# A change to a kernel

A Trainium2 kernel in raw Bass. Each change is traced through the code before it is run; then its result is given, and at the end why.

## The inputs

From the reference program:

~~~python
kernel_name = 'mk_gnn_ffn_d1_gnn_r8_6ff0ff'
~~~

The reference program's inputs, by name, type and shape:

~~~text
x: float32 [6250, 512]
src: int32 [100000]
dst: int32 [100000]
edge_attr_8: float32 [100000, 8]
L0_gnn_W: float32 [512, 512]
L0_gnn_b: float32 [512]
L0_gnn_w_att_src: float32 [8, 64]
L0_gnn_w_att_dst: float32 [8, 64]
L0_ffn_Wa: float32 [3, 160, 160]
L0_ffn_ba: float32 [3, 160]
L0_ffn_Ws: float32 [3, 160, 160]
L0_ffn_bs: float32 [3, 160]
~~~

## The kernel

This version passes the check below. Parts that the changes do not touch are left out, as marked.

~~~python
from contextlib import ExitStack
import concourse.bass as bass
import numpy as np
from concourse import mybir
F32 = mybir.dt.float32
I32 = mybir.dt.int32
BF16 = mybir.dt.bfloat16
ALU = mybir.AluOpType
ACT = mybir.ActivationFunctionType
AX = mybir.AxisListType.X
P = 128
N, D, HEADS, E = 6250, 512, 8, 100000
HD = D // HEADS
SLOPE = 0.2
EPS = 1e-5
NODE_TILES = -(-N // P)
NODES = NODE_TILES * P
ROWS = NODES + P
NOWHERE = NODES
DC = D // P
HALF = D // 2 + HEADS // 2
ROW = 2 * HALF
GROUP = 7
GROUP_EDGES = P * GROUP
GROUPS = -(-E // GROUP_EDGES)
EDGE_TILES = GROUPS * GROUP
SLOTS = 6
EARLY_GROUPS = 2
# ... lines 29 to 37 stand in the diff
SAFE_WIDTH = 64.0
GE = 160
REM = GE - P
RESULT, CARRY_OUT = 100, 101
NIB_A, NIB_B, OP_ADD_IN, OP_SUB_IN = 0, 1, 35, 36
X_OP_ADD, X_OP_SUB = 105, 106
OPS_AT = 16
PAIRS = OPS_AT + 18
COMBOS = [(0, 0), (0, 1), (1, 0), (1, 1)]
# ... lines 47 to 52 stand in the diff
    return rows.rearrange("p (a w) -> p a w", a=2)[:, :, 0:D // 2].rearrange("p a (h d) -> p a h d", d=HD)
def row_halves(rows):
    return rows.rearrange("p (a w) -> p a w", a=2)[:, :, 0:D // 2]
def row_heads(rows):
    return rows.rearrange("p (a w) -> p a w", a=2)[:, :, D // 2:HALF]
def rows_heads(rows):
    return rows.rearrange("p k (a w) -> p k a w", a=2)[:, :, :, D // 2:HALF]
def by_half(heads):
    return heads.rearrange("p (a h) -> p a h", a=2)
def tiles_by_half(heads):
    return heads.rearrange("p k (a h) -> p k a h", a=2)
def wide(values):
# ... lines 65 to 96 left out
def gather_group(pool, t, keep, g, freed=None):
    for j in range(GROUP):
# ... lines 99 to 103 left out
        ).then_inc(keep["s_g"][g % SLOTS], 16)
def project(nc, top, banks, t, keep):
    with ExitStack() as ctx:
        def sb(name, shape, dt=F32):
            return ctx.enter_context(nc.sbuf_tensor(name, shape, dt))
# ... lines 109 to 116 stand in the diff
        w1_rest = late_slot[:, 5 * P:10 * P].rearrange("p (u m) -> p u m", m=P)
        w1_half = late_slot[:, 10 * P:25 * P].bitcast(BF16).rearrange("p (i u m) -> p i u m", i=6, m=P)
        w1_part = [w1_half[:, i, :, :] for i in range(3)]
        w1_sum = [w1_half[:, 3 + i, :, :] for i in range(2)]
        w1_pick = sb("w1_pick", [PAIRS, 3])
        eps = keep["eps"]
        bias = sb("bias", [P, D])
# ... lines 124 to 126 left out
        xT = sb("xT", [P, X, DC, P])
        less_mean = sb("less_mean", [P, X, 1])
        spare = sb("spare", [P, D])
        squares = sb("squares", [P, X, 1])
# ... lines 131 to 137 stand in the diff
        steps = sb("steps", [P, GROUPS - 1])
        over = sb("over", [P, GROUPS])
        least = sb("least", [P, GROUPS])
        spread = sb("spread", [P, SPREAD])
# ... lines 142 to 150 left out
        bases = keep["bases"]
# ... lines 152 to 155 left out
        s_part, s_zero, s_eps = sem("part_set"), sem("zeros_set"), sem("eps_set")
        s_ztab = sem("zeros_stored")
        s_x = [sem(f"x_loaded{i}") for i in range(X)]
        s_xT = [sem(f"xT_loaded{i}") for i in range(X)]
        s_out = [sem(f"hrow_stored{i}") for i in range(R)]
# ... lines 161 to 163 left out
        gathered, s_g = keep["gathered"], keep["s_g"]
        def filled(n, slots):
            return 16 * (n // slots + 1)
        with nc.Block() as block:
            @block.sync
            def _(sp):
# ... lines 170 to 179 left out
                def store_parts(b):
                    sp.wait_ge(d["split"], 5 * (b + 1))
                    rows = t["shifts"][b * BATCH * P:(b + 1) * BATCH * P, :]
# ... lines 183 to 228 left out
                for b in range(NODE_TILES // BATCH - 2, NODE_TILES // BATCH):
                    sp.wait_ge(s_ptab[b % 2], filled(b, 2))
            @block.gpsimd
            def _(pool):
# ... lines 233 to 238 stand in the diff
                        pool.wait_ge(d["esrc"], n - 1)
                        pool.wait_ge(d["edst"], n - 1)
                    pool.wait_ge(d["row"], n + 1)
# ... lines 242 to 251 left out
            def _(dve):
# ... lines 253 to 255 left out
                def scale(n):
# ... lines 257 to 264 left out
                def leaky(n):
                    dve.wait_ge(d["leak"], n + 1)
                    values = row_halves(hrow[:, n % R, :])
# ... lines 268 to 277 left out
                def split(b):
                    whole = keep["edst"][:, b * BATCH * HEADS:(b + 1) * BATCH * HEADS].rearrange("p (n h) -> p n h", h=HEADS)
                    hi, mid, lo = (parts3[:, b % 2, :, i, :] for i in range(3))
                    left = rest[:, b % 2, :, :]
                    dve.wait_ge(d["edst"], (b + 1) * BATCH)
                    if b >= 2:
                        dve.wait_ge(s_ptab[b % 2], filled(b - 2, 2))
                    nc.vector.tensor_copy(hi, whole).then_inc(d["split"], 1)
                    dve.wait_ge(d["split"], 5 * b + 1)
                    nc.vector.tensor_tensor(left, whole, hi, ALU.subtract).then_inc(d["split"], 1)
                    dve.wait_ge(d["split"], 5 * b + 2)
                    nc.vector.tensor_copy(mid, left).then_inc(d["split"], 1)
                    dve.wait_ge(d["split"], 5 * b + 3)
                    nc.vector.tensor_tensor(left, left, mid, ALU.subtract).then_inc(d["split"], 1)
                    dve.wait_ge(d["split"], 5 * b + 4)
                    nc.vector.tensor_copy(lo, left).then_inc(d["split"], 1)
                chained = 0
                def chain(ins):
                    nonlocal chained
                    chained += 1
                    ins.then_inc(d["chain"], 1)
                def after_chain():
                    dve.wait_ge(d["chain"], chained)
                def edges(step):
                    at = 2 * HEADS
# ... lines 303 to 318 left out
                    elif step == 4:
# ... lines 320 to 325 left out
                        chain(nc.vector.tensor_tensor(over[:, 0:GROUPS - 1], over[:, 0:GROUPS - 1], steps[:, :],
                                                      ALU.subtract))
                    elif step == 5:
                        after_chain()
# ... lines 330 to 335 stand in the diff
                                                      None, ALU.add))
                def highest_of(first, last):
                    return esrc[:, first:last, :, :].rearrange("p n s h -> p (s h) n")
                for c in range(DC):
                    dve.wait_ge(d["mean"], 1)
                    nc.vector.tensor_tensor(wc[:, c, :], wt[:, c, :], ps_mean[:, :], ALU.subtract).then_inc(d["wc"], 1)
# ... lines 342 to 378 left out
                chain(nc.vector.tensor_reduce(keep["general"][:, :], excess[:, :], AX, ALU.max))
# ... lines 380 to 400 left out
            def _(pe):
# ... lines 402 to 423 left out
            def _(act):
                def measure(n):
                    act.wait_ge(s_x[n % X], filled(n, X))
                    nc.scalar.activation(spare[:, :], xt[:, n % X, :], ACT.Copy, scale=-1.0 / D,
                                         accum_out=less_mean[:, n % X, :]).then_inc(d["centre"], 1)
                    act.wait_ge(d["centre"], n + 1)
                    nc.scalar.activation(spare[:, :], xt[:, n % X, :], ACT.Square, bias=less_mean[:, n % X, :],
                                         accum_out=squares[:, n % X, :]).then_inc(d["squares"], 1)
                    act.wait_ge(d["squares"], n + 1)
                    if n >= X:
                        act.wait_ge(d["rstd"], n - X + 1)
                    nc.scalar.activation(std[:, n % X, :], squares[:, n % X, :], ACT.Sqrt, bias=eps[:, 0:1],
                                         scale=1.0 / D).then_inc(d["std"], 1)
# ... lines 437 to 455 left out
def attend_any(nc, top, banks, t, keep, branch_semaphores):
    with ExitStack() as ctx:
        def sb(name, shape, dt=F32):
            return ctx.enter_context(nc.sbuf_tensor(name, shape, dt))
        def sem(name):
            branch_semaphores.append(top.enter_context(nc.semaphore(name)))
            return branch_semaphores[-1]
        before = sb("before", [P, P])
# ... lines 464 to 496 left out
        s_src, s_dst, s_dc, s_put = sem("src_idx_set"), sem("dst_idx_set"), sem("dcol_set"), sem("put_idx_set")
# ... lines 498 to 501 left out
        done = {k: sem("any_" + k) for k in names}
        chain = "same earlier n_earlier put_f score e tile_max coef".split()
        s_chain = sem("any_chain")
        s_scaled = sem("any_scaled")
        with nc.Block() as block:
# ... lines 507 to 621 left out
            def _(act):
# ... lines 623 to 626 left out
            def _(pe):
# ... lines 628 to 641 left out
def attend_windows(nc, top, psum, t, keep, branch_semaphores):
    with ExitStack() as ctx:
        def sb(name, shape, dt=F32):
            return ctx.enter_context(nc.sbuf_tensor(name, shape, dt))
        def sem(name):
            return branch_semaphores.pop() if branch_semaphores else top.enter_context(nc.semaphore(name))
# ... lines 648 to 650 left out
        Q = 3
        PARTS = 3 * HEADS
        gathered, s_g = keep["gathered"], keep["s_g"]
# ... lines 654 to 662 left out
        summed = sb("summed", [P, Q, ROW])
        carried = sb("carried", [P, GROUPS - 1])
        ident16 = sb("w_ident16", [P, P], BF16)
# ... lines 666 to 671 stand in the diff
        s_put = [sem(f"w_stored{i}") for i in range(Q)]
        s_win = [sem(f"w_window_loaded{i}") for i in range(M)]
        names = ("member member_t memberT edge_dst at_dst raised shift score leaky diff ex coef msg sums evac").split()
        d = {k: sem("w_" + k) for k in names}
# ... lines 676 to 684 left out
        def stage(g, do):
            if 0 <= g < GROUPS:
                do(g)
        with nc.Block() as block:
            @block.sync
            def _(sp):
# ... lines 691 to 697 left out
                def store(g):
                    base = base_of(g)
                    if g >= 1:
                        sp.wait_ge(s_put[(g - 1) % Q], 16 * ((g - 1) // Q + 1))
                    sp.wait_ge(d["evac"], g + 1)
                    sp.dma_start(t["agg"][bass.ds(base, P), :], summed[:, g % Q, :]).then_inc(s_put[g % Q], 16)
# ... lines 704 to 709 stand in the diff
            def _(pool):
                for g in range(EARLY_GROUPS, GROUPS):
# ... lines 712 to 714 left out
            def _(dve):
# ... lines 716 to 749 left out
                def messages(g):
# ... lines 751 to 757 left out
                    for j in range(GROUP):
                        values = row_values(gathered[:, s, j, :])
# ... lines 760 to 765 stand in the diff
                dve.wait_ge(s_no_kept, 1)
                for u in rounds(5, 0):
                    stage(u, scores)
# ... lines 769 to 774 stand in the diff
                    pe.wait_ge(d["member"], g + 1)
                    if g >= 1:
# ... lines 777 to 817 left out
            def _(act):
# ... lines 819 to 830 left out
                def evacuate(g):
                    act.wait_ge(d["sums"], GROUP * (g + 1))
# ... lines 833 to 871 stand in the diff
        active2 = sb("active2", [P, F, C])
        featsT = sb("featsT", [PAIRS, 2, C * P], BF16)
        h1 = sb("h1", [P, 5, C * P])
        h2 = sb("h2", [P, 5, C * P])
        outsT = sb("outsT", [P, C * P])
        v3 = sb("v3", [P, C, 8])
        added = sb("added", [P, C, 3])
        subbed = sb("subbed", [P, C, 3])
        value = sb("value", [P, C, 3])
# ... lines 881 to 883 left out
        hot = sb("hot", [P, C, 2, 16])
        carry = sb("carry", [P, C])
        layer = banks[0:5]
# ... lines 887 to 899 stand in the diff
        def tiles(c):
            return min(c * C, NODE_TILES)
        def rounds(lead, drain):
            return range(-lead, ALL + drain)
# ... lines 904 to 909 stand in the diff
                def load_x(c, k):
# ... lines 911 to 923 stand in the diff
                    sp.wait_ge(d["tail"], TAIL_STEPS * (c + 1))
                    if k == C:
                        sp.dma_start(t["out"][c * C * P:(c + 1) * C * P, :].rearrange("(k p) n -> p k n", p=P),
                                     res[:, c % R, :, :]).then_inc(s_out[c % R], 16)
                    else:
# ... lines 929 to 936 stand in the diff
            @block.gpsimd
            def _(pool):
                def add_x(c, k):
# ... lines 940 to 953 stand in the diff
                    pool.wait_ge(d["choose"], done + 2)
                    nc.gpsimd.tensor_tensor(both[:, 0:k, 1], both[:, 0:k, 0], add, ALU.mult).then_inc(d["choose"], 1)
                    pool.wait_ge(d["choose"], done + 3)
                    nc.gpsimd.tensor_tensor(picks[:, c % F, 0:k, 1], both[:, 0:k, 0], both[:, 0:k, 1], ALU.subtract
                                            ).then_inc(d["choose"], 1)
                    pool.wait_ge(d["choose"], done + 4)
                    nc.gpsimd.tensor_tensor(active[:, c % F, 0:k], picks[:, c % F, 0:k, 0], picks[:, c % F, 0:k, 1],
                                            ALU.add).then_inc(d["choose"], 1)
                    pool.wait_ge(d["choose"], done + 5)
                    nc.gpsimd.tensor_tensor(active2[:, c % F, 0:k], active[:, c % F, 0:k], active[:, c % F, 0:k],
# ... lines 964 to 970 stand in the diff
                    act.wait_ge(d["mean_var"], tiles(c + 1))
                    if c >= 2:
                        act.wait_ge(d["rstd"], c - 1)
                    nc.scalar.activation(std[:, c % 2, 0:k], mean_var[:, c % 2, 0:k, 1], ACT.Sqrt, bias=eps[:, 0:1]
                                         ).then_inc(d["std"], 1)
                def normal(c, k):
                    act.wait_ge(d["affine"], 2 * (c + 1))
                    if c >= 2:
                        act.wait_ge(d["hits"], tiles(c - 1))
# ... lines 980 to 986 stand in the diff
                    act.wait_ge(d["affine"], 2 * (c + 1))
# ... lines 988 to 994 stand in the diff
                    act.wait_ge(d["feats_t"], c + 1)
                    if c >= 2:
                        act.wait_ge(d["mm1"], 5 * (c - 1))
                    nc.scalar.activation(featsT[:, c % 2, 0:k * P], feats_t[0:PAIRS, 0:k * P], ACT.Copy
                                         ).then_inc(d["featsT"], 1)
# ... lines 1000 to 1012 left out
                def keep_outs(c, k):
                    act.wait_ge(d["wide"], c + 1)
                    nc.scalar.activation(outsT[:, 0:k * P], y3[:, 0:k * P], ACT.Copy).then_inc(d["outsT"], 1)
                nc.scalar.activation(ident16[:, :], keep["ident"][:, :], ACT.Copy).then_inc(s_i16, 1)
                for c in rounds(2, 1):
# ... lines 1018 to 1027 stand in the diff
                def transpose(c, k):
                    pe.wait_ge(d["ops"], 5 * (c + 1))
                    pe.wait_ge(d["nibbles"], tiles(c + 1))
# ... lines 1031 to 1050 left out
                def layer2_tiles(c, k):
                    w = k * P
                    for g in range(4):
                        part = slice(REM * g, REM * (g + 1))
# ... lines 1055 to 1057 left out
                    for g in range(4):
                        part = slice(REM * g, REM * (g + 1))
# ... lines 1060 to 1062 left out
                def layer3_wide(c, k):
# ... lines 1064 to 1070 left out
                    nc.tensor.matmul(y3[0:32, 0:w], w3[:, 4, :], h2[:, 4, 0:w], start=False, stop=True
                                     ).then_inc(d["wide"], 1)
                def layer3_fold(c, k):
                    pe.wait_ge(d["outsT"], c + 1)
                    for j in range(k):
# ... lines 1076 to 1082 stand in the diff
                    if c < ALL:
                        layer1(c, size(c), (0, 1, 2, 3))
                    stage(c - 1, layer3_wide)
                    if c < ALL:
                        layer1(c, size(c), (4,))
                    stage(c + 1, transpose)
                    stage(c, layer2_wide)
                    stage(c - 1, layer3_fold)
                    stage(c, layer2_tiles)
            @block.vector
# ... lines 1093 to 1113 stand in the diff
                    for j in range(k):
                        nc.vector.bn_aggr(mean_var[:, c % 2, j, :], stats[:, j, :]).then_inc(d["mean_var"], 1)
                def affine(c, k):
                    dve.wait_ge(d["std"], c + 1)
                    if c >= 2:
                        dve.wait_ge(d["y"], tiles(c - 1))
                        dve.wait_ge(d["res"], tiles(c - 1))
                    nc.vector.reciprocal(rstd[:, c % 2, 0:k], std[:, c % 2, 0:k]).then_inc(d["rstd"], 1)
                    dve.wait_ge(d["rstd"], c + 1)
                    nc.vector.scalar_tensor_tensor(offset[:, c % 2, 0:k], mean_var[:, c % 2, 0:k, 0], -1.0,
# ... lines 1124 to 1169 stand in the diff
                    dve.wait_ge(d["y3"], c + 1)
                    nc.vector.tensor_tensor(v3[:, 0:k, :], y3[:, 0:8 * k].rearrange("p (k o) -> p k o", o=8),
                                            b3[:, :].unsqueeze(1).to_broadcast([P, k, 8]), ALU.add
                                            ).then_inc(d["tail"], 1)
# ... lines 1174 to 1187 left out
                    nc.vector.tensor_scalar_add(shifted[:, 0:k, :], clipped[:, 0:k, :], ROUNDER).then_inc(d["tail"], 1)
                    dve.wait_ge(d["tail"], done + 6)
                    nc.vector.tensor_scalar_add(rounded[:, 0:k, :], shifted[:, 0:k, :], -ROUNDER).then_inc(d["tail"], 1)
                    dve.wait_ge(d["tail"], done + 7)
                    dve.wait_ge(d["res"], tiles(c + 1))
# ... lines 1193 to 1198 left out
                    for j in range(k):
                        place = res[:, c % R, j, 128:160]
                        dve.wait_ge(d["hot"], tiles(c) + j + 1)
                        nc.vector.scalar_tensor_tensor(place, hot[:, j, :, :].rearrange("p a b -> p (a b)"),
                                                       active2[:, c % F, j:j + 1], place, ALU.mult, ALU.add
                                                       ).then_inc(d["placed"], 1)
# ... lines 1205 to 1221 stand in the diff
    "x": (NODES, D), "xT": (NODE_TILES, P, DC, P), "wt": (D, D), "bias": (P, D), "w_both": (P, 2, D), "ident": (P, P),
    "first_dst": (P, GROUPS),
    "src": (P, GROUPS, GROUP), "dst": (P, GROUPS, GROUP), "node_no": (P, P), "dist": (P, EDGE_TILES, HEADS), "before": (P, P),
    "w1": (PAIRS, 5, P), "w1_pick": (PAIRS, 3), "w2": (P, 13, P), "w3": (P, 5, 32), "fold": (P, 8), "b2": (P, 5), "b3": (P, 8),
    "countdown": (P, 64), "digits": (P, 2, 16),
}
def program(nc, t):
    with ExitStack() as top:
        def sb(name, shape, dt=F32):
            return top.enter_context(nc.sbuf_tensor("k_" + name, shape, dt))
        keep = {
# ... lines 1233 to 1236 left out
            "bases": sb("bases", [P, GROUPS]),
            "bases_int": sb("bases_int", [1, GROUPS], I32),
            "eps": sb("eps", [P, 1]),
# ... lines 1240 to 1242 left out
            "fold": sb("fold", [P, 8]),
            "b2": sb("b2", [P, 5]),
# ... lines 1245 to 1250 stand in the diff
            "general": sb("general", [P, 1], I32),
            "ident": top.enter_context(nc.sbuf_tensor("ident", [P, P], F32)),
            "edst": top.enter_context(nc.sbuf_tensor("edst", [P, NODE_TILES * HEADS], F32)),
        }
        psum = top.enter_context(nc.psum_tensor("bank", [P, 8, 512], F32))
        banks = [psum[:, i, :] for i in range(8)]
        t["h"] = nc.dram_tensor("table_h", (ROWS, ROW), F32).ap()
        t["agg"] = nc.dram_tensor("table_agg", (ROWS, ROW), F32).ap()
# ... lines 1259 to 1274 stand in the diff
    a["x"] = np.zeros((NODES, D), np.float32)
    a["x"][:N] = x
    a["wt"] = L0_gnn_W.T
# ... lines 1278 to 1301 left out
    for g, (net, pos) in enumerate(COMBOS):
        w, b = nets[net]
        last = slice(REM * g, REM * (g + 1))
        for part in range(3):
            rows = [(4 * part + pos, w[0][:, NIB_A]), (4 * part + 2 + pos, w[0][:, NIB_B]), (12 + part, b[0])]
            for i in range(3):
                at = OPS_AT + 6 * i + 2 * part
# ... lines 1309 to 1320 left out
        for out, row in outs:
# ... lines 1322 to 1325 left out
    a["countdown"] = np.broadcast_to(np.tile(16.0 - np.arange(16), 4).astype(np.float32), (P, 64))
# ... lines 1327 to 1335 left out
    for name, shape in SHAPES.items():
# ... lines 1337 to 1342 left out
~~~

## The check

Each version is built for the chip and then run in the instruction-level simulator with its race detector on. The run must end, and the outputs must be finite and agree with the reference within bounds. A version can fail by a data race, a semaphore race, a deadlock, NaN or inf, wrong values, a read of memory that it has not written, or a refusal by the build. The simulator fills memory that was never written with NaN and refuses most reads of bytes that still belong to an earlier tile.

## Change 1, to the kernel above

~~~diff
--- before.py
+++ after.py
@@ -29,9 +29,13 @@
 EARLY_TILES = 40
 BATCH = 7
 DIST_PIECES = 8
-MEASURES = 5
+MEASURES = 6
+AHEAD = 2
+READY = 60
+FRONT_ROUND = 68
+FRONT_STEP = 12
 SPREAD = 2 * HEADS + MEASURES
-SPREAD_DONE = 19
+SPREAD_DONE = 20
 TINY = 1e-30
 FAR = 1 << 20
 LOWEST = -3e38
@@ -47,6 +51,8 @@
 OUTS = 6
 CHUNK = 4
 CHUNKS = NODE_TILES // CHUNK
+X_SLOTS, AGG_SLOTS, OUT_SLOTS = 4, 2, 4
+HEAD = 112
 CHOOSE_STEPS = 6
 TAIL_STEPS = 9
 def row_values(rows):
@@ -109,8 +115,7 @@
         def sem(name):
             return top.enter_context(nc.semaphore(name))
         X, R, B = 4, 6, 4
-        wt = sb("wt", [P, DC, D])
-        wc = sb("wc", [P, DC, D])
+        wt, wc = (keep["x_ahead"][:, i, :, :] for i in range(2))
         part = sb("part", [P, P])
         late_slot = keep["gathered"][0:PAIRS, SLOTS - 1, :, :].rearrange("p j w -> p (j w)")
         w1_raw = late_slot[:, 0:5 * P].rearrange("p (u m) -> p u m", m=P)
@@ -131,7 +136,7 @@
         std = sb("std", [P, X, 1])
         rstd = sb("rstd", [P, X, 1])
         hrow = sb("hrow", [P, R, ROW])
-        prod = sb("prod", [P, 2, 2, D])
+        prod = keep["agg_ahead"][:, :, 0:D].rearrange("p (s w) d -> p s w d", s=2)
         esrc = sb("esrc", [P, NODE_TILES, 2, HEADS])
         parts3 = sb("parts3", [P, 2, BATCH, 3, HEADS], BF16)
         rest = sb("parts_rest", [P, 2, BATCH, HEADS])
@@ -233,6 +238,9 @@
                 nc.gpsimd.memset(part[:, :], 1.0 / D).then_inc(s_part, 1)
                 nc.gpsimd.memset(eps[:, :], EPS).then_inc(s_eps, 1)
                 nc.gpsimd.memset(zeros[:, :], 0.0).then_inc(s_zero, 1)
+                nc.gpsimd.memset(keep["feats"][:, :, :, 12:15], 1.0).then_inc(s_zero, 1)
+                nc.gpsimd.memset(keep["feats"][:, :, :, 15:16], 0.0).then_inc(s_zero, 1)
+                pool.wait_ge(s_zero, 3)
                 pool.wait_ge(s_both, 16)
                 for n in range(NODE_TILES):
                     if n >= 2:
@@ -330,6 +338,8 @@
                         chain(nc.vector.tensor_reduce(spread[:, at + 4:at + 5], over[:, 0:GROUPS - 1], AX, ALU.max))
                         chain(nc.vector.tensor_scalar(spread[:, at:at + 1], spread[:, at:at + 1], -float(P - 1), None,
                                                       ALU.add))
+                        chain(nc.vector.tensor_scalar(spread[:, at + 5:at + 6], bases[:, READY + 1:READY + 2], -1.0,
+                                                      float(AHEAD * CHUNK * P), ALU.mult, ALU.add))
                         chain(nc.vector.tensor_scalar(spread[:, at + 1:at + 2], spread[:, at + 1:at + 2], -1.0, None,
                                                       ALU.mult))
                         chain(nc.vector.tensor_scalar(spread[:, at + 2:at + 3], spread[:, at + 2:at + 3], -float(P),
@@ -666,6 +676,12 @@
         member_t = psum[:, 4, :].bitcast(BF16)
         coef = psum[:, 6, 0:GROUP * HEADS]
         node_no = psum[:, 6, GROUP * HEADS:GROUP * HEADS + P]
+        rsum = sb("rsum_ahead", [P, CHUNK, HEADS])
+        spare = feature_spare(sb)
+        x, agg, y = keep["x_ahead"], keep["agg_ahead"], keep["y"]
+        wsum, stats, mean_var, std = keep["wsum"], keep["stats"], keep["mean_var"], keep["std"]
+        rstd, more, offset = keep["rstd"], keep["more"], keep["offset"]
+        fin = keep["d"]
         s_no_kept = sem("node_no_kept")
         s_carried, s_i16 = sem("carried_set"), sem("w_ident16_set")
         s_pool_on = sem("w_pool_went_on")
@@ -704,6 +720,18 @@
                 for u in rounds(6, 2):
                     stage(u + 6, load_window)
                     stage(u - 2, store)
+                    for c in range(AHEAD):
+                        rows = slice(c * CHUNK * P, (c + 1) * CHUNK * P)
+                        if u == 20 + c:
+                            sp.dma_start(x[:, c, :, :], t["x"][rows, :].rearrange("(k p) n -> p k n", p=P)
+                                         ).then_inc(keep["s_x"][c], 16)
+                        if u == READY + 3 + FRONT_STEP * c:
+                            if c == 0:
+                                sp.wait_ge(s_put[READY % Q], 16 * (READY // Q + 1))
+                            else:
+                                sp.wait_ge(fin["x1"], CHUNK * c)
+                            sp.dma_start(agg[:, :, :], t["agg"][rows, :].rearrange("(k p) n -> p k n", p=P)
+                                         ).then_inc(keep["s_agg"][c], 16)
                 for g in range(GROUPS - Q, GROUPS):
                     sp.wait_ge(s_put[g % Q], 16 * (g // Q + 1))
             @block.gpsimd
@@ -760,6 +788,46 @@
                         nc.vector.tensor_tensor(
                             values, values, by_half(coef[:, j * HEADS:(j + 1) * HEADS]).unsqueeze(3)
                             .to_broadcast([P, 2, HEADS // 2, HD]), ALU.mult).then_inc(d["msg"], 1)
+                def add_row(c, j):
+                    n = c * CHUNK + j
+                    if j == 0:
+                        dve.wait_ge(keep["s_agg"][c], 16)
+                        dve.wait_ge(keep["s_x"][c], 16)
+                        nc.vector.tensor_scalar_max(tiles_by_half(wsum[:, :, :]), rows_heads(agg[:, :, :]), TINY
+                                                    ).then_inc(fin["wsum"], 1)
+                        dve.wait_ge(fin["wsum"], c + 1)
+                        nc.vector.reciprocal(rsum[:, :, :], wsum[:, :, :]).then_inc(fin["rsum"], 1)
+                        dve.wait_ge(fin["rsum"], c + 1)
+                    values = row_values(agg[:, j, :])
+                    nc.vector.tensor_tensor(values, values, by_half(rsum[:, j, :]).unsqueeze(3)
+                                            .to_broadcast([P, 2, HEADS // 2, HD]), ALU.mult).then_inc(fin["scaled"], 1)
+                    dve.wait_ge(fin["scaled"], n + 1)
+                    row = x[:, c, j, :].rearrange("p (a w) -> p a w", a=2)
+                    nc.vector.tensor_tensor(row, row, row_halves(agg[:, j, :]), ALU.add).then_inc(fin["x1"], 1)
+                    dve.wait_ge(fin["x1"], n + 1)
+                    nc.vector.bn_stats(stats[:, j, :], x[:, c, j, :]).then_inc(fin["stats"], 1)
+                def measure(c):
+                    dve.wait_ge(fin["stats"], (c + 1) * CHUNK)
+                    for j in range(CHUNK):
+                        nc.vector.bn_aggr(mean_var[:, c, j, :], stats[:, j, :]).then_inc(fin["mean_var"], 1)
+                def affine(c):
+                    dve.wait_ge(fin["std"], c + 1)
+                    nc.vector.reciprocal(rstd[:, c, :], std[:, c, :]).then_inc(fin["rstd"], 1)
+                    dve.wait_ge(fin["rstd"], c + 1)
+                    nc.vector.scalar_tensor_tensor(offset[:, c, :], mean_var[:, c, :, 0], -1.0, rstd[:, c, :],
+                                                   ALU.mult, ALU.mult).then_inc(fin["affine"], 1)
+                    nc.vector.tensor_scalar_add(more[:, c, :], rstd[:, c, :], 1.0).then_inc(fin["affine"], 1)
+                def front(u):
+                    for c in range(AHEAD):
+                        step = u - FRONT_ROUND - FRONT_STEP * c
+                        if step in (0, 1, 2, 3):
+                            add_row(c, step)
+                        if step == 4:
+                            measure(c)
+                        if step == 7:
+                            affine(c)
+                        if step == 10:
+                            make_features(nc, dve, keep, spare, c, CHUNK)
                 nc.vector.tensor_copy(node_no, keep["node_no"][:, :]).then_inc(s_no_kept, 1)
                 nc.vector.scalar_tensor_tensor(carried[:, :], keep["bases"][:, 0:GROUPS - 1], keep["node_col"][:, 0:1],
                                                keep["bases"][:, 1:], ALU.add, ALU.is_equal).then_inc(s_carried, 1)
@@ -769,6 +837,7 @@
                     stage(u + 1, look_up)
                     stage(u + 5, make_member)
                     stage(u, messages)
+                    front(u)
             @block.tensor
             def _(pe):
                 def transpose(g):
@@ -833,39 +902,94 @@
                     if g >= Q:
                         act.wait_ge(s_put[g % Q], 16 * (g // Q))
                     copy(summed[:, g % Q, :].rearrange("p (a w) -> p a w", a=2), sums_of(g)).then_inc(d["evac"], 1)
+                def front(u):
+                    for c in range(AHEAD):
+                        step = u - FRONT_ROUND - FRONT_STEP * c
+                        if step == 5:
+                            act.wait_ge(fin["mean_var"], (c + 1) * CHUNK)
+                            nc.scalar.activation(std[:, c, :], mean_var[:, c, :, 1], ACT.Sqrt, bias=keep["eps"][:, 0:1]
+                                                 ).then_inc(fin["std"], 1)
+                        if step == 8:
+                            act.wait_ge(fin["affine"], 2 * (c + 1))
+                            for j in range(CHUNK):
+                                nc.scalar.activation(y[:, c, j, :], x[:, c, j, 0:HEAD], ACT.Identity,
+                                                     bias=offset[:, c, j:j + 1], scale=rstd[:, c, j:j + 1]
+                                                     ).then_inc(fin["y"], 1)
                 copy(ident16[:, :], keep["ident"][:, :]).then_inc(s_i16, 1)
                 for u in rounds(5, 2):
                     stage(u, exps)
                     stage(u - 2, evacuate)
                     stage(u + 4, turn_member)
-def finish(nc, top, banks, t, keep):
+                    front(u)
+def feature_spare(sb):
+    return {"hits": sb("hits", [P, CHUNK, 64]), "best": sb("best", [P, CHUNK, 4]), "first": sb("first", [P, CHUNK, 4]),
+            "ops_rest": sb("ops_rest", [P, CHUNK, 2])}
+def make_features(nc, dve, keep, spare, c, k):
+    y, feats, flags, countdown, d = (keep[n] for n in ("y", "feats", "flags", "countdown", "d"))
+    hits, best, first, ops_rest = (spare[n] for n in ("hits", "best", "first", "ops_rest"))
+    s = c % 2
+    dve.wait_ge(d["y"], tiles_to(c + 1))
+    if c >= 2:
+        dve.wait_ge(d["feats_t"], c - 1)
+    def ops(part):
+        return feats[:, s, 0:k, OPS_AT:].rearrange("p k (i w o) -> p k i w o", i=3, w=3)[:, :, part]
+    def spread(in_):
+        return in_.unsqueeze(2).to_broadcast([P, k, 3, 2])
+    codes = y[:, s, 0:k, X_OP_ADD:X_OP_SUB + 1]
+    nc.vector.tensor_copy(ops(0), spread(codes)).then_inc(d["ops"], 1)
+    for j in range(k):
+        nc.vector.scalar_tensor_tensor(hits[:, j, :], y[:, s, j, 16:80], 0.5, countdown[:, :],
+                                       ALU.is_gt, ALU.mult).then_inc(d["hits"], 1)
+    dve.wait_ge(d["ops"], 5 * c + 1)
+    nc.vector.tensor_tensor(ops_rest[:, 0:k, :], codes, ops(0)[:, :, 0, :], ALU.subtract
+                            ).then_inc(d["ops"], 1)
+    if c >= 2:
+        dve.wait_ge(d["choose"], CHOOSE_STEPS * (c - 1))
+    nc.vector.tensor_scalar(flags[:, c % 2, 0:k, :], y[:, s, 0:k, 0:3], 0.5, None, ALU.is_gt
+                            ).then_inc(d["flags"], 1)
+    dve.wait_ge(d["ops"], 5 * c + 2)
+    nc.vector.tensor_copy(ops(1), spread(ops_rest[:, 0:k, :])).then_inc(d["ops"], 1)
+    dve.wait_ge(d["hits"], tiles_to(c + 1))
+    nc.vector.tensor_reduce(best[:, 0:k, :], hits[:, 0:k, :].rearrange("p k (f j) -> p k f j", j=16),
+                            AX, ALU.max).then_inc(d["best"], 1)
+    dve.wait_ge(d["ops"], 5 * c + 3)
+    nc.vector.tensor_tensor(ops_rest[:, 0:k, :], ops_rest[:, 0:k, :], ops(1)[:, :, 0, :],
+                            ALU.subtract).then_inc(d["ops"], 1)
+    dve.wait_ge(d["best"], 2 * c + 1)
+    nc.vector.tensor_scalar(first[:, 0:k, :], best[:, 0:k, :], -1.0, 16.0, ALU.mult, ALU.add
+                            ).then_inc(d["best"], 1)
+    dve.wait_ge(d["ops"], 5 * c + 4)
+    nc.vector.tensor_copy(ops(2), spread(ops_rest[:, 0:k, :])).then_inc(d["ops"], 1)
+    dve.wait_ge(d["best"], 2 * c + 2)
+    for j in range(k):
+        nc.vector.scalar_tensor_tensor(
+            feats[:, s, j, 0:12].rearrange("p (w f) -> p w f", w=3),
+            best[:, j, :].unsqueeze(1).to_broadcast([P, 3, 4]), 0.0,
+            first[:, j, :].unsqueeze(1).to_broadcast([P, 3, 4]), ALU.is_gt, ALU.mult
+        ).then_inc(d["nibbles"], 1)
+def tiles_to(c):
+    return min(c * CHUNK, NODE_TILES)
+def finish(nc, banks, t, keep, done):
     with ExitStack() as ctx:
         def sb(name, shape, dt=F32):
-            return ctx.enter_context(nc.sbuf_tensor(name, shape, dt))
-        def sem(name):
-            return top.enter_context(nc.semaphore(name))
-        C, X, A, R, F = CHUNK, 4, 2, 4, 3
-        HEAD = 112
+            return ctx.enter_context(nc.sbuf_tensor(f"{name}_after_{done}", shape, dt))
+        C, X, A, R, F = CHUNK, X_SLOTS, AGG_SLOTS, OUT_SLOTS, 3
         w1, w2, w3, b2, b3 = keep["w1"], keep["w2"], keep["w3"], keep["b2"], keep["b3"]
         countdown, digits, eps, fold = keep["countdown"], keep["digits"], keep["eps"], keep["fold"]
-        x = sb("x_in", [P, X, C, D])
-        agg = sb("agg_in", [P, A, C, ROW])
-        y = sb("y", [P, 2, C, HEAD])
+        x_late = sb("x_late", [P, X - AHEAD, C, D])
+        agg = [keep["agg_ahead"], sb("agg_late", [P, C, ROW])]
+        y = keep["y"]
         res = sb("res", [P, R, C, D])
-        wsum = sb("wsum", [P, C, HEADS])
-        stats = sb("fstats", [P, C, 6])
-        mean_var = sb("fmean_var", [P, 2, C, 2])
-        std = sb("fstd", [P, 2, C])
-        rstd = sb("frstd", [P, 2, C])
-        more = sb("more", [P, 2, C])
-        offset = sb("offset", [P, 2, C])
-        hits = sb("hits", [P, C, 64])
-        best = sb("best", [P, C, 4])
-        first = sb("first", [P, C, 4])
-        feats = sb("feats", [P, 2, C, PAIRS], BF16)
-        ops_rest = sb("ops_rest", [P, C, 2])
+        wsum = keep["wsum"]
+        stats = keep["stats"]
+        mean_var = keep["mean_var"]
+        std = keep["std"]
+        rstd = keep["rstd"]
+        more = keep["more"]
+        offset = keep["offset"]
+        feats = keep["feats"]
         ident16 = sb("fident16", [P, P], BF16)
-        flags = sb("flags", [P, C, 3])
+        flags = keep["flags"]
         both = sb("both", [P, C, 2])
         picks = sb("picks", [P, F, C, 2])
         active = sb("active", [P, F, C])
@@ -887,13 +1011,10 @@
         rsum = banks[5][:, 0:C * HEADS].rearrange("p (k h) -> p k h", h=HEADS)
         feats_t = banks[6][:, :].bitcast(BF16)
         y3 = banks[7]
-        s_ones, s_i16 = sem("feats_ones_set"), sem("fin_ident16_set")
-        s_x = [sem(f"chunk_x_loaded{i}") for i in range(X)]
-        s_agg = [sem(f"chunk_agg_loaded{i}") for i in range(A)]
-        s_out = [sem(f"out_stored{i}") for i in range(R)]
-        names = ("wsum rsum scaled x1 stats mean_var std rstd affine y res ops nibbles best hits flags choose "
-                 "feats_t featsT mm1 h1 mm2 h2 wide outsT y3 tail hot placed").split()
-        d = {k: sem("fin_" + k) for k in names}
+        s_i16, s_x, s_agg, s_out, d = (keep[n] for n in ("s_i16", "s_x", "s_agg", "s_out", "d"))
+        spare = feature_spare(sb)
+        def x(c):
+            return keep["x_ahead"][:, c % X, :, :] if c % X < AHEAD else x_late[:, c % X - AHEAD, :, :]
         ALL = CHUNKS + 1
         def size(c):
             return C if c < CHUNKS else NODE_TILES - CHUNKS * C
@@ -904,6 +1025,9 @@
         def stage(c, do):
             if 0 <= c < ALL:
                 do(c, size(c))
+        def front(c, do):
+            if done <= c < ALL:
+                do(c, size(c))
         with nc.Block() as block:
             @block.sync
             def _(sp):
@@ -911,13 +1035,13 @@
                     if c >= X:
                         sp.wait_ge(d["res"], tiles(c - X + 1))
                     rows = slice(c * C * P, (c * C + k) * P)
-                    sp.dma_start(x[:, c % X, 0:k, :], t["x"][rows, :].rearrange("(k p) n -> p k n", p=P)
+                    sp.dma_start(x(c)[:, 0:k, :], t["x"][rows, :].rearrange("(k p) n -> p k n", p=P)
                                  ).then_inc(s_x[c % X], 16)
                 def load_agg(c, k):
                     if c >= A:
                         sp.wait_ge(d["x1"], tiles(c - A + 1))
                     rows = slice(c * C * P, (c * C + k) * P)
-                    sp.dma_start(agg[:, c % A, 0:k, :], t["agg"][rows, :].rearrange("(k p) n -> p k n", p=P)
+                    sp.dma_start(agg[c % A][:, 0:k, :], t["agg"][rows, :].rearrange("(k p) n -> p k n", p=P)
                                  ).then_inc(s_agg[c % A], 16)
                 def store(c, k):
                     sp.wait_ge(d["placed"], tiles(c + 1))
@@ -929,8 +1053,8 @@
                         rows = N - c * C * P
                         sp.dma_start(t["out"][N - rows:N, :], res[0:rows, c % R, 0, :]).then_inc(s_out[c % R], 16)
                 for c in rounds(4, 2):
-                    stage(c + 4, load_agg)
-                    stage(c + 4, load_x)
+                    front(c + 4, load_agg)
+                    front(c + 4, load_x)
                     stage(c - 1, store)
                 for c in range(ALL - R, ALL):
                     sp.wait_ge(s_out[c % R], 16 * (c // R + 1))
@@ -940,14 +1064,14 @@
                     pool.wait_ge(s_x[c % X], 16 * (c // X + 1))
                     for j in range(k):
                         pool.wait_ge(d["scaled"], tiles(c) + j + 1)
-                        row = x[:, c % X, j, :].rearrange("p (a w) -> p a w", a=2)
-                        nc.gpsimd.tensor_tensor(row, row, row_halves(agg[:, c % A, j, :]), ALU.add).then_inc(d["x1"], 1)
+                        row = x(c)[:, j, :].rearrange("p (a w) -> p a w", a=2)
+                        nc.gpsimd.tensor_tensor(row, row, row_halves(agg[c % A][:, j, :]), ALU.add).then_inc(d["x1"], 1)
                 def choose(c, k):
                     pool.wait_ge(d["flags"], c + 1)
                     if c >= F:
                         pool.wait_ge(d["tail"], TAIL_STEPS * (c - F + 1))
                         pool.wait_ge(d["placed"], tiles(c - F + 1))
-                    mark, add, sub = (flags[:, 0:k, i] for i in range(3))
+                    mark, add, sub = (flags[:, c % 2, 0:k, i] for i in range(3))
                     done = CHOOSE_STEPS * c
                     nc.gpsimd.tensor_tensor(picks[:, c % F, 0:k, 0], mark, add, ALU.mult).then_inc(d["choose"], 1)
                     nc.gpsimd.tensor_tensor(both[:, 0:k, 0], mark, sub, ALU.mult).then_inc(d["choose"], 1)
@@ -964,7 +1088,7 @@
                                             ALU.add).then_inc(d["choose"], 1)
                 for c in rounds(3, 0):
                     stage(c + 1, choose)
-                    stage(c + 3, add_x)
+                    front(c + 3, add_x)
             @block.scalar
             def _(act):
                 def root(c, k):
@@ -980,7 +1104,7 @@
                         act.wait_ge(d["ops"], 5 * (c - 1))
                         act.wait_ge(d["flags"], c - 1)
                     for j in range(k):
-                        nc.scalar.activation(y[:, c % 2, j, :], x[:, c % X, j, 0:HEAD], ACT.Identity,
+                        nc.scalar.activation(y[:, c % 2, j, :], x(c)[:, j, 0:HEAD], ACT.Identity,
                                              bias=offset[:, c % 2, j:j + 1], scale=rstd[:, c % 2, j:j + 1]
                                              ).then_inc(d["y"], 1)
                 def result(c, k):
@@ -988,7 +1112,7 @@
                     if c >= R:
                         act.wait_ge(s_out[c % R], 16 * (c // R))
                     for j in range(k):
-                        nc.scalar.activation(res[:, c % R, j, :], x[:, c % X, j, :], ACT.Identity,
+                        nc.scalar.activation(res[:, c % R, j, :], x(c)[:, j, :], ACT.Identity,
                                              bias=offset[:, c % 2, j:j + 1], scale=more[:, c % 2, j:j + 1]
                                              ).then_inc(d["res"], 1)
                 def features(c, k):
@@ -1018,10 +1142,10 @@
                     if 0 <= c < ALL:
                         relu1(c, size(c), (0, 1, 2, 3, 4))
                     stage(c - 1, keep_outs)
+                    stage(c + 1, features)
                     stage(c + 1, result)
-                    stage(c + 2, root)
-                    stage(c + 2, normal)
-                    stage(c + 1, features)
+                    front(c + 2, root)
+                    front(c + 2, normal)
                     stage(c, relu2)
             @block.tensor
             def _(pe):
@@ -1076,7 +1200,6 @@
                         last = nc.tensor.matmul(y3[:, 8 * j:8 * j + 8], outsT[:, j * P:(j + 1) * P], fold[:, :],
                                                 start=True, stop=True)
                     last.then_inc(d["y3"], 1)
-                pe.wait_ge(s_ones, 2)
                 pe.wait_ge(s_i16, 1)
                 stage(0, transpose)
                 for c in rounds(0, 1):
@@ -1093,21 +1216,21 @@
             def _(dve):
                 def scale(c, k):
                     dve.wait_ge(s_agg[c % A], 16 * (c // A + 1))
-                    ak = agg[:, c % A, 0:k, :]
+                    ak = agg[c % A][:, 0:k, :]
                     nc.vector.tensor_scalar_max(tiles_by_half(wsum[:, 0:k, :]), rows_heads(ak), TINY
                                                 ).then_inc(d["wsum"], 1)
                     dve.wait_ge(d["wsum"], c + 1)
                     nc.vector.reciprocal(rsum[:, 0:k, :], wsum[:, 0:k, :]).then_inc(d["rsum"], 1)
                     dve.wait_ge(d["rsum"], c + 1)
                     for j in range(k):
-                        values = row_values(agg[:, c % A, j, :])
+                        values = row_values(agg[c % A][:, j, :])
                         nc.vector.tensor_tensor(values, values, by_half(rsum[:, j, :]).unsqueeze(3)
                                                 .to_broadcast([P, 2, HEADS // 2, HD]), ALU.mult
                                                 ).then_inc(d["scaled"], 1)
                 def measure(c, k):
                     for j in range(k):
                         dve.wait_ge(d["x1"], tiles(c) + j + 1)
-                        nc.vector.bn_stats(stats[:, j, :], x[:, c % X, j, :]).then_inc(d["stats"], 1)
+                        nc.vector.bn_stats(stats[:, j, :], x(c)[:, j, :]).then_inc(d["stats"], 1)
                     dve.wait_ge(d["stats"], tiles(c + 1))
                     if c >= 2:
                         dve.wait_ge(d["std"], c - 1)
@@ -1124,46 +1247,7 @@
                                                    rstd[:, c % 2, 0:k], ALU.mult, ALU.mult).then_inc(d["affine"], 1)
                     nc.vector.tensor_scalar_add(more[:, c % 2, 0:k], rstd[:, c % 2, 0:k], 1.0).then_inc(d["affine"], 1)
                 def features(c, k):
-                    s = c % 2
-                    dve.wait_ge(d["y"], tiles(c + 1))
-                    if c >= 2:
-                        dve.wait_ge(d["feats_t"], c - 1)
-                    def ops(part):
-                        return feats[:, s, 0:k, OPS_AT:].rearrange("p k (i w o) -> p k i w o", i=3, w=3)[:, :, part]
-                    def spread(in_):
-                        return in_.unsqueeze(2).to_broadcast([P, k, 3, 2])
-                    codes = y[:, s, 0:k, X_OP_ADD:X_OP_SUB + 1]
-                    nc.vector.tensor_copy(ops(0), spread(codes)).then_inc(d["ops"], 1)
-                    for j in range(k):
-                        nc.vector.scalar_tensor_tensor(hits[:, j, :], y[:, s, j, 16:80], 0.5, countdown[:, :],
-                                                       ALU.is_gt, ALU.mult).then_inc(d["hits"], 1)
-                    dve.wait_ge(d["ops"], 5 * c + 1)
-                    nc.vector.tensor_tensor(ops_rest[:, 0:k, :], codes, ops(0)[:, :, 0, :], ALU.subtract
-                                            ).then_inc(d["ops"], 1)
-                    if c >= 1:
-                        dve.wait_ge(d["choose"], CHOOSE_STEPS * c)
-                    nc.vector.tensor_scalar(flags[:, 0:k, :], y[:, s, 0:k, 0:3], 0.5, None, ALU.is_gt
-                                            ).then_inc(d["flags"], 1)
-                    dve.wait_ge(d["ops"], 5 * c + 2)
-                    nc.vector.tensor_copy(ops(1), spread(ops_rest[:, 0:k, :])).then_inc(d["ops"], 1)
-                    dve.wait_ge(d["hits"], tiles(c + 1))
-                    nc.vector.tensor_reduce(best[:, 0:k, :], hits[:, 0:k, :].rearrange("p k (f j) -> p k f j", j=16),
-                                            AX, ALU.max).then_inc(d["best"], 1)
-                    dve.wait_ge(d["ops"], 5 * c + 3)
-                    nc.vector.tensor_tensor(ops_rest[:, 0:k, :], ops_rest[:, 0:k, :], ops(1)[:, :, 0, :],
-                                            ALU.subtract).then_inc(d["ops"], 1)
-                    dve.wait_ge(d["best"], 2 * c + 1)
-                    nc.vector.tensor_scalar(first[:, 0:k, :], best[:, 0:k, :], -1.0, 16.0, ALU.mult, ALU.add
-                                            ).then_inc(d["best"], 1)
-                    dve.wait_ge(d["ops"], 5 * c + 4)
-                    nc.vector.tensor_copy(ops(2), spread(ops_rest[:, 0:k, :])).then_inc(d["ops"], 1)
-                    dve.wait_ge(d["best"], 2 * c + 2)
-                    for j in range(k):
-                        nc.vector.scalar_tensor_tensor(
-                            feats[:, s, j, 0:12].rearrange("p (w f) -> p w f", w=3),
-                            best[:, j, :].unsqueeze(1).to_broadcast([P, 3, 4]), 0.0,
-                            first[:, j, :].unsqueeze(1).to_broadcast([P, 3, 4]), ALU.is_gt, ALU.mult
-                        ).then_inc(d["nibbles"], 1)
+                    make_features(nc, dve, keep, spare, c, k)
                 def tail(c, k):
                     done = TAIL_STEPS * c
                     dve.wait_ge(d["choose"], CHOOSE_STEPS * (c + 1))
@@ -1205,17 +1289,15 @@
                     dve.wait_ge(d["tail"], done + 8)
                     nc.vector.tensor_tensor(res[:, c % R, 0:k, 160], res[:, c % R, 0:k, 160], carry[:, 0:k], ALU.add
                                             ).then_inc(d["tail"], 1)
-                nc.vector.memset(feats[:, :, :, 12:15], 1.0).then_inc(s_ones, 1)
-                nc.vector.memset(feats[:, :, :, 15:16], 0.0).then_inc(s_ones, 1)
                 for c in rounds(3, 2):
-                    stage(c + 1, features)
-                    stage(c + 2, measure)
+                    front(c + 1, features)
+                    front(c + 2, measure)
                     if c < 0:
-                        stage(c + 2, affine)
-                        stage(c + 3, scale)
+                        front(c + 2, affine)
+                        front(c + 3, scale)
                     else:
-                        stage(c + 3, scale)
-                        stage(c + 2, affine)
+                        front(c + 3, scale)
+                        front(c + 2, affine)
                     stage(c - 1, tail)
 ROUNDER = 1.5 * 2.0 ** 23
 SHAPES = {
@@ -1245,6 +1327,18 @@
             "b3": sb("b3", [P, 8]),
             "countdown": sb("countdown", [P, 64]),
             "digits": sb("digits", [P, 2, 16]),
+            "x_ahead": sb("x_ahead", [P, AHEAD, CHUNK, D]),
+            "agg_ahead": sb("agg_ahead", [P, CHUNK, ROW]),
+            "y": sb("y", [P, 2, CHUNK, HEAD]),
+            "wsum": sb("wsum", [P, CHUNK, HEADS]),
+            "stats": sb("fstats", [P, CHUNK, 6]),
+            "mean_var": sb("fmean_var", [P, 2, CHUNK, 2]),
+            "std": sb("fstd", [P, 2, CHUNK]),
+            "rstd": sb("frstd", [P, 2, CHUNK]),
+            "more": sb("more", [P, 2, CHUNK]),
+            "offset": sb("offset", [P, 2, CHUNK]),
+            "feats": sb("feats", [P, 2, CHUNK, PAIRS], BF16),
+            "flags": sb("flags", [P, 2, CHUNK, 3]),
             "reach": sb("reach", [P, 2 * HEADS]),
             "node_no": sb("node_no", [P, P]),
             "node_col": sb("node_col", [P, 1]),
@@ -1259,16 +1353,29 @@
         t["maxima"] = nc.dram_tensor("table_maxima", (ROWS, 2 * HEADS), F32).ap()
         t["shifts"] = nc.dram_tensor("table_shifts", (ROWS, 3 * HEADS), BF16).ap()
         keep["s_g"] = [top.enter_context(nc.semaphore(f"gathered{i}")) for i in range(SLOTS)]
+        def sem(name):
+            return top.enter_context(nc.semaphore(name))
+        keep["s_i16"] = sem("fin_ident16_set")
+        keep["s_x"] = [sem(f"chunk_x_loaded{i}") for i in range(X_SLOTS)]
+        keep["s_agg"] = [sem(f"chunk_agg_loaded{i}") for i in range(AGG_SLOTS)]
+        keep["s_out"] = [sem(f"out_stored{i}") for i in range(OUT_SLOTS)]
+        names = ("wsum rsum scaled x1 stats mean_var std rstd affine y res ops nibbles best hits flags choose "
+                 "feats_t featsT mm1 h1 mm2 h2 wide outsT y3 tail hot placed").split()
+        keep["d"] = {k: sem("fin_" + k) for k in names}
         branch_semaphores = []
-        with nc.sbuf_tensor("gathered", [P, SLOTS, GROUP, ROW], F32) as gathered:
-            keep["gathered"] = gathered
+        with ExitStack() as ring:
+            keep["gathered"] = ring.enter_context(nc.sbuf_tensor("gathered", [P, SLOTS, GROUP, ROW], F32))
             project(nc, top, banks, t, keep)
-            _, (general,) = nc.values_load_multi_w_load_instructions(keep["general"][0:1, 0:1], min_val=0, max_val=1)
-            with nc.If(general):
+        _, (general,) = nc.values_load_multi_w_load_instructions(keep["general"][0:1, 0:1], min_val=0, max_val=1)
+        with nc.If(general):
+            with nc.sbuf_tensor("gathered_any", [P, SLOTS, GROUP, ROW], F32):
                 attend_any(nc, top, banks, t, keep, branch_semaphores)
-            with nc.Else():
+            finish(nc, banks, t, keep, 0)
+        with nc.Else():
+            with nc.sbuf_tensor("gathered_on", [P, SLOTS, GROUP, ROW], F32) as gathered:
+                keep["gathered"] = gathered
                 attend_windows(nc, top, psum, t, keep, branch_semaphores)
-        finish(nc, top, banks, t, keep)
+            finish(nc, banks, t, keep, AHEAD)
 def layout(x, src, dst, edge_attr_8, L0_gnn_W, L0_gnn_b, L0_gnn_w_att_src, L0_gnn_w_att_dst,
            L0_ffn_Wa, L0_ffn_ba, L0_ffn_Ws, L0_ffn_bs):
     a = {}
~~~

### Trace

1. The hunks, in order:
- Constants: `MEASURES` 6, `SPREAD_DONE` 20, `AHEAD`, `READY`, `FRONT_ROUND`, `FRONT_STEP`, slot counts and `HEAD`.
- `project`: `wt`/`wc` become views of `keep["x_ahead"]`, and `prod` a view of `agg_ahead`. Pool memsets the `feats` constants and counts `s_zero` to 3. One more `chain` writes `spread[:, at+5]`.
- `attend_windows`: `rsum_ahead` and spare buffers. SP loads x and agg for chunks 0 and 1. VectorE and ScalarE get `front(u)`.
- `make_features` is factored out.
- `finish`: takes `done`, and buffers and semaphores come from `keep`. `x(c)` and `agg[...]` are split between early and late storage. `flags` gets two slots. ScalarE's `features` moves earlier. `front` skips chunks below `done`.
- `program`: new `keep` buffers and semaphores. `gathered` is closed after `project` and re-allocated per branch. `finish` is built in both branches.

2. Shapes. `x_ahead` is [P,2,4,512]. Each `wt`/`wc` view is [P,4,512], equal to [P,DC,D]. `agg_ahead[:, :, 0:D]` is [P,4,512] and splits to [P,2,2,512]. The step between the two w entries is now 520, not 512. A reader that merged w with heads would notice, but the reading lines are left out. `row_values` handles strided halves of 260, the same as before.

3. Measures. `SPREAD` = 16+6 = 22 and at = 16, so column 21 exists. One chain is added, so 19 becomes 20. It reads `bases[:, 61]` and gives 1024 − bases[61], positive when group 61 starts below node 1024. GROUPS = ceil(100000/896) = 112, so index 61 exists. If the edges, ordered by destination, were spread evenly, group 61 would start near node 3400 and the measure would be negative. The reduction into `general` is only partly printed.

4. `feats` constants. The memsets cover 12:15 and 15:16, and later writes cover 0:12 and 16:34. PAIRS is 34, so every column is written. Could a wait for `s_zero` at 1 be met by a memset other than `zeros`? The `zeros` memset comes first of the three on Pool, whose queue the Trainium skill (PSUM, engine vs sequencer instructions) calls strict FIFO, and each instruction completes only when all eight cores have. Value 1 therefore still means `zeros`. `pool.wait_ge(s_zero, 3)` completes the constants before the block ends, so removing `s_ones` leaves nothing unordered.

5. Is agg complete when SP reads it? At u = 63 SP has issued store(61) and then waits `s_put[0]` ≥ 16*(20+1) = 336. That is store 60, with slot-0 stores 0,3,...,60 counted 21 times. Store g waits for store g−1 on its own semaphore, so stores 0 to 60 have all landed. Store 61 may be in flight, but the new measure puts its base at 1024 or above, past rows 0..1023. Chunk 1's read at u = 75 covers 512..1023 and is covered the same way. Between the two loads, `sp.wait_ge(fin["x1"], 4)` covers the last read of `agg_ahead`. This closes.

6. Deadlock in the windows loop?
- SP at 63 needs evac 61, from ScalarE at u = 62, and store 61 needs ScalarE at u = 63. VectorE waits for this load only at 68, and `load_window(69)` is already issued.
- VectorE at 72 does `measure(0)`, ScalarE at 73 takes the root, and VectorE at 75 does `affine(0)`. ScalarE at 76 writes y, and VectorE at 78 builds the features.
- For chunk 1: SP at 75 needs x1 = 4, from VectorE at 71. VectorE uses it at 80, and features run at 90, below 112.
- Does ScalarE at 73 need a later VectorE item? exps(73) needs scores(73), and turn_member(77) needs make_member(77), made at VectorE's u = 72. No wait points forward past the waiting VectorE step.

7. Hazards in `add_row`. `wsum`, `rsum`, `scaled` and `x1` are each waited before the dependent read. The VectorE page warns that same-engine read-after-write needs the semaphore, and every such pair here has one. `measure` waits stats ≥ 4(c+1). `affine` reads `mean_var` after std, which followed mean_var. `more` follows the rstd wait. `make_features` waits y ≥ 4, then 8. `hits` is waited before `best`, and each `ops` step before the next. This closes.

8. Counts entering `finish(…, 2)`: wsum 2, rsum 2, scaled 8, x1 8, stats 8, mean_var 8, std 2, rstd 2, affine 4, y 8, ops 10, nibbles 8, hits 8, flags 2, best 4. s_x = 16,16,0,0 and s_agg = 16,16.
- Chunk 2: `load_agg(2)` waits x1 ≥ 4 and gives s_agg[0] = 32, and `scale(2)` waits 16*(1+1) = 32. `load_x(2)` gives s_x[2] = 16, as wanted. `scale(2)` then waits wsum 3.
- Chunk 3: x1 ≥ 8, s_agg[1] = 32.
- Chunk 4: x slot 0 waits res ≥ 4 and gives s_x[0] = 32.
- The last chunk, 12, has one tile: tiles(13) = min(52,49) = 49, and `tiles_to` gives the same.

9. Startup of that `finish`. PE's transpose(0) finds ops ≥ 5 and nibbles ≥ 4. ScalarE at c = −1 does features(0), then result(0) with affine ≥ 2. VectorE at c = −1 does scale(2). Pool does choose(0), then add_x(2). VectorE at c = 0 does measure(2), scale(3), then affine(2), which needs std 3 and res 4. ScalarE at c = 0 does relu1(0), features(1), result(1), root(2). features(1) needs PE's transpose(1), which follows layer1(0) and waits on ops ≥ 10, already met. This closes.

10. Does the moved ScalarE `features` form a cycle in a middle trip? At loop c it waits for transpose(c+1), which waits for VectorE features(c+1). That needs y from ScalarE's loop c−1. Before it, VectorE ran tail(c−2), whose y3 needs keep_outs(c−2) at ScalarE loop c−1. PE's layer3_wide(c−1) before the transpose needs relu2(c−1), also loop c−1. No cycle. At the end, `stage` drops c+1 = 13.

11. `flags[:, c % 2]`: features(2) waits choose ≥ 6, which is all of choose(0), the old reader of slot 0. The early chunks fill slots 0 and 1 only. The local `done` in `choose` and `tail` does not touch the closure in `front`. In the general branch `done` = 0, so `front` equals the old `stage`.

12. Names and semaphores. `finish` suffixes its tensors with `_after_0` and `_after_2`, `keep` prefixes `k_`, and the windows branch takes the names `hits`, `best`, `first`, `ops_rest` that the old `finish` had. The semaphore set is the old one without `s_ones`.

13. `gathered` is closed and `gathered_on` opened. Groups 0 and 1 were gathered in `project` into the old handle, and the windows branch reads slots 0 and 1 through the new one. Are they the same bytes? No tensor opened in `top` after `gathered` is printed, `project`'s own tensors close with its stack, and shape and dtype are equal, so scoped allocation gives the same address. The s_g waits still order the DMAs. Initialised bytes stay initialised, unless the simulator tracks owners per raw tensor; the Trainium skill does not say. `gathered_any` holds the same space while `keep["gathered"]` still names the old handle there.

14. Space. `x_ahead` 16384, `agg_ahead` 8320, `y` 3584 and small ones add about 30 KiB to the attention branches. `gathered` is 87360. `project` gives back 24576. The windows total cannot be formed, as lines are left out. `finish` runs with `gathered` released.

15. Weighing: ordering, counts and loops all close. What remains is the handle alias, the unseen readers of `prod`, and the space in the windows branch. The riskiest new access is the early agg read while stores continue. It is closed by the wait on `s_put[READY % Q]` together with the measure on `bases[:, READY + 1]`. The forecast is a pass.

Verdict before the run: it passes the check (chance of passing: 76 in 100).

### Result

The version read memory that it had not written, or went out of bounds.

~~~text
RuntimeError: Attempt to read data for sbuf tensor gathered_on (id: 119) accessed memory that's potentially conflicting with
  - gathered (line 1367, 
~~~

## Trying a fix

Step 13 names the alias and its proviso: `gathered_on` (id 119) reads groups that `project` wrote through `gathered` (line 1367; the message is cut there), and the re-allocation set that off. A repair must keep one handle to its last read; overlaying `finish` there also avoids using closed handles.

~~~diff
--- before.py
+++ after.py
@@ -977,8 +977,12 @@
         w1, w2, w3, b2, b3 = keep["w1"], keep["w2"], keep["w3"], keep["b2"], keep["b3"]
         countdown, digits, eps, fold = keep["countdown"], keep["digits"], keep["eps"], keep["fold"]
-        x_late = sb("x_late", [P, X - AHEAD, C, D])
-        agg = [keep["agg_ahead"], sb("agg_late", [P, C, ROW])]
+        ring = keep["gathered"][:, :, :, :].rearrange("p s j w -> p (s j w)")
+        x_end = (X - AHEAD) * C * D
+        agg_end = x_end + C * ROW
+        res_end = agg_end + R * C * D
+        x_late = ring[:, 0:x_end].rearrange("p (s k n) -> p s k n", s=X - AHEAD, k=C)
+        agg = [keep["agg_ahead"], ring[:, x_end:agg_end].rearrange("p (k w) -> p k w", k=C)]
         y = keep["y"]
-        res = sb("res", [P, R, C, D])
+        res = ring[:, agg_end:res_end].rearrange("p (s k n) -> p s k n", s=R, k=C)
         wsum = keep["wsum"]
         stats = keep["stats"]
@@ -1364,17 +1368,14 @@
         keep["d"] = {k: sem("fin_" + k) for k in names}
         branch_semaphores = []
-        with ExitStack() as ring:
-            keep["gathered"] = ring.enter_context(nc.sbuf_tensor("gathered", [P, SLOTS, GROUP, ROW], F32))
+        with nc.sbuf_tensor("gathered", [P, SLOTS, GROUP, ROW], F32) as gathered:
+            keep["gathered"] = gathered
             project(nc, top, banks, t, keep)
-        _, (general,) = nc.values_load_multi_w_load_instructions(keep["general"][0:1, 0:1], min_val=0, max_val=1)
-        with nc.If(general):
-            with nc.sbuf_tensor("gathered_any", [P, SLOTS, GROUP, ROW], F32):
+            _, (general,) = nc.values_load_multi_w_load_instructions(keep["general"][0:1, 0:1], min_val=0, max_val=1)
+            with nc.If(general):
                 attend_any(nc, top, banks, t, keep, branch_semaphores)
-            finish(nc, banks, t, keep, 0)
-        with nc.Else():
-            with nc.sbuf_tensor("gathered_on", [P, SLOTS, GROUP, ROW], F32) as gathered:
-                keep["gathered"] = gathered
+                finish(nc, banks, t, keep, 0)
+            with nc.Else():
                 attend_windows(nc, top, psum, t, keep, branch_semaphores)
-            finish(nc, banks, t, keep, AHEAD)
+                finish(nc, banks, t, keep, AHEAD)
 def layout(x, src, dst, edge_attr_8, L0_gnn_W, L0_gnn_b, L0_gnn_w_att_src, L0_gnn_w_att_dst,
            L0_ffn_Wa, L0_ffn_ba, L0_ffn_Ws, L0_ffn_bs):
~~~

The early groups are now written and read through one live `gathered`, so no second owner remains. `finish` overlays 4096 + 2080 + 8192 = 14368 of its 21840 floats per partition, in disjoint slices, after the attention block ends. `finish` holds about 30 KB more than before, likely below the limit. The remaining risks are left-out uses of `res` as a tensor and a second fault in the early chunks that this read hid. Chance of passing: 77 in 100.

The patched version passed the check.

The run confirms that one live `gathered` cures the fault for the check (not run on a chip); the overlay in `finish` was not tested alone. No order is added and the early chunks stay. Given up is the release of `gathered` before `finish`. That the bytes read were the early groups is likely: the code that starts those gathers is left out. Two sentences of the try go too far. By the same rule, gathering those groups under the new name would also serve, so keeping one handle is one repair and not the only one. And the printed lines of `finish` in change 1 use no `gathered` handle, so the overlay there avoids no closed handle: it saves space while `gathered` stays open.

## Why change 1 failed

The rule is the check's own: most reads are refused where the bytes still belong to an earlier tensor. Before the change, one `with` over `project` and both attention branches kept writer and reader on the same handle. With equal shape and the same place in the nesting, both names likely start at one address, so on a chip the data would be intact; the message shows overlap, not equal addresses.

On a chip. Only the checker objects to this; by the code and the pages no harm to the result on a chip follows (not run).

The trace in hindsight. Step 13 met the place and closed it wrongly. It argued from equal addresses, "unless the simulator tracks owners per raw tensor", and left that proviso open. The check answers it: the simulator "refuses most reads of bytes that still belong to an earlier tile". `range(EARLY_GROUPS, GROUPS)` beside the two `nc.sbuf_tensor` calls pointed to it before the run.

The same step noted that under `gathered_any` the old handle stays in `keep` and left it there. If the unprinted lines of `attend_any` use `keep["gathered"]`, that branch uses a tensor after its scope has closed; the patched version keeps the handle open. The message names `gathered_on`, so the failing run took the windows branch and showed nothing of this one.

Step 15 then ranked the early `agg` read as the riskiest access, although it had listed the handle alias as an open item.

To carry over. When a change closes an SBUF tensor and opens another over any of its bytes, of whatever shape, list every byte written under the old name and read under the new one before the new one has written it. Even at an equal address this checker refuses most such reads.
